# A change to a kernel

A Trainium2 kernel in raw Bass. Each change is traced through the code before it is run; then its result is given, and at the end why.

## The inputs

From the reference program:

~~~python
kernel_name = 'mk_prb_d1_jaxref_r4_b799e8'
~~~

The reference program's inputs, by name, type and shape:

~~~text
L0_attn_x: float32 [16, 1024, 256]
L0_attn_Wq: float32 [256, 256]
L0_attn_bq: float32 [256]
L0_attn_Wk: float32 [256, 256]
L0_attn_bk: float32 [256]
L0_attn_Wv: float32 [256, 256]
L0_attn_bv: float32 [256]
L0_attn_Wo: float32 [256, 256]
L0_attn_bo: float32 [256]
L0_attn_token_positions: int32 [512]
L0_ffn_W_fc: float32 [1024, 256]
L0_ffn_W_proj: float32 [256, 1024]
~~~

## The kernel

This version passes the check below. Parts that the changes do not touch are left out, as marked.

~~~python
from contextlib import ExitStack
import numpy as np
import concourse.bass as bass
from concourse import mybir
F32, F32R, BF16, I32 = mybir.dt.float32, mybir.dt.float32r, mybir.dt.bfloat16, mybir.dt.int32
ALU, ACT, AX = mybir.AluOpType, mybir.ActivationFunctionType, mybir.AxisListType
P = 128
B, S, D = 16, 1024, 256
H, DK, F = 16, 16, 1024
NF = DK // 2
THETA, LN_EPS, SCALE = 10000.0, 1e-5, 1.0 / DK ** 0.5
BETA, THRESHOLD, STEPS = 0.9, 1.0, 5
NT = S // P
G = 512
NG = S // G
KD = D // P
NFT = F // P
NTILE = H // 2
NQUAD = H // 4
VW = DK + 1
MASKED = -1e30
BOUND_HALF = 131 / 256
HEADROOM = 60.0 / SCALE
GAP_LIMIT = (64.0 / SCALE + HEADROOM) / (BOUND_HALF + 0.5)
UNITS = [((0, 0),), ((1, 0), (3, 0)), ((2, 0), (6, 1)), ((0, 1),), ((4, 1),), ((5, 1), (7, 1)), ((1, 1),), ((2, 1),),
         ((3, 1),)]
assert sorted(x for u in UNITS for x in u) == [(kt, g) for kt in range(NT) for g in range(NG) if (g + 1) * G > kt * P]
NU = len(UNITS)
NUNIT = NQUAD * NU
NSLOT = 2
NSTEP = NUNIT // 2
NFC = NG * NFT
HB = 4
def first_query(kt, g):
    return max(kt * P, g * G)
def width(kt, g):
    return (g + 1) * G - first_query(kt, g)
def column(n, seg):
    return sum(width(*x) for x in UNITS[n % NU][:seg])
assert all(column(n, len(UNITS[n])) == G for n in range(NU))
def diagonals(n):
    return [column(n, seg) for seg, (kt, g) in enumerate(UNITS[n % NU]) if kt // (G // P) == g]
RUNS = {2: ((0, 0), (1, 0), (1, 1), (2, 0)), 3: ((3, 0), (4, 0)), 4: ((5, 0), (5, 1), (6, 0)), 5: ((7, 0), (8, 0), (2, 1)),
        6: ((9, 0), (10, 0), (10, 1), (11, 0)), 7: ((12, 0), (13, 0)), 8: ((14, 0), (14, 1), (15, 0)),
        9: ((16, 0), (17, 0), (11, 1))}
RUN_AT = {n + h * NSTEP // 2: [(u + 2 * NU * h, seg) for u, seg in run] for h in range(2) for n, run in RUNS.items()}
WEIGHED = [x for n in sorted(RUN_AT) for x in RUN_AT[n]]
NSEG = len(WEIGHED)
assert len(set(WEIGHED)) == NSEG == NQUAD * sum(map(len, UNITS))
LAST_RUN = RUN_AT.pop(NSTEP)
BUFFER = (0, 1, 2, 3, 4, 0, 1, 3, 4, 0, 1, 2, 3, 0, 1, 0, 3, 0, 1, 0, 2, 3, 4, 0, 1, 3, 4, 0, 1, 2, 3, 0, 1, 0, 3, 1)
NPB = 1 + max(BUFFER)
BEFORE = [max(m for m in range(n - NUNIT, n) if BUFFER[m % NUNIT] == BUFFER[n]) for n in range(NUNIT)]
WEIGHED_BY = [1 + max(n for n, (m, seg) in enumerate(WEIGHED) if m == u) for u in range(NUNIT)]
GROUP_END = {}
for place, (u, seg) in enumerate(WEIGHED):
    GROUP_END[u // NU, UNITS[u % NU][seg][1]] = place + 1
GROUP_START = [0] + list(GROUP_END.values())[:-1]
assert list(GROUP_END) == [(q, g) for q in range(NQUAD) for g in range(NG)]
NUMER_AT = {n: end for n, run in RUN_AT.items() for end in GROUP_END if WEIGHED[GROUP_END[end] - 1] == run[-1]}
NUMER_AT[0] = (NQUAD - 1, NG - 1)
assert len(NUMER_AT) == NQUAD * NG
MASKS_BEFORE = [sum(bool(diagonals(m)) for m in range(n)) for n in range(NUNIT + 1)]
NMASK = MASKS_BEFORE[-1]
V_AT = {0: (0, 1)}
V_EARLY = {1: (2, 3)}
T_AT = {1: (0, 1, 2), 2: (3,)}
QK_AT = {2: ((0, 0), (0, 1)), 3: ((1, 0), (1, 1)), 4: ((2, 0), (2, 1)), 5: ((3, 0), (3, 1))}
O_AT = {3: 0, 4: 1, 5: 2, 6: 3}
NORM_AT = 7
MLP = ({10: 5}, {10: 3}, {6: 0, 7: 1, 8: 2, 9: 4, 11: 7, 12: 8, 13: 10, 14: 11, 15: 13, 16: 14},
       {8: (0,), 9: (1, 2), 10: (4,), 11: (5, 6), 12: (7,), 13: (8, 9), 14: (10,), 15: (11, 12), 16: (13,), 17: (14, 15)},
       {8: 3, 10: 6, 12: 9, 14: 12, 16: 15})
MLP_FIRST = tuple({n: x for n, x in t.items() if (max(x) if isinstance(x, tuple) else x) < NFT} for t in MLP)
MLP_FINAL = ({}, {}, {3: 8, 4: 9, 5: 10, 6: 11, 10: 14, 12: 15},
             {7: (8,), 8: (9,), 9: (10,), 11: (11,), 12: (12,), 13: (13,), 14: (14,), 15: (15,)}, {7: 12, 8: 13})
for tables, items in ((MLP, range(NFC)), (MLP_FIRST, range(NFT)), (MLP_FINAL, range(NFT, NFC))):
    assert sorted([*tables[0].values(), *tables[2].values(), *tables[4].values()]) == list(items)
    assert sorted([*tables[1].values(), *sum(tables[3].values(), ())]) == list(items)
def mlp_of(first, final):
    return MLP_FIRST if first else MLP_FINAL if final else MLP
DIVIDE_LAST, INVERT_LAST, INVERT_AT, DIVIDE_AT = 3, 1, 11, 14
LOW_QK_AT = {4: 0, 5: 1, 6: 2, 7: 3}
SUM_QK_AT = HIGH_QK_AT = {3: 0, 4: 1, 5: 2, 6: 3}
Y0_AT, Y1_AT, Y_FINAL_AT = 12, 17, 15
SPIKES_HERE = {8 + 2 * a + part: (a, part) for a in range(2) for part in range(2)}
SPIKES_FINAL = {16 + a: a for a in range(2)}
SPIKES_NEXT = {14 + 2 * a + part: (a, part) for a in range(2) for part in range(2)}
BIAS_HERE_AT, BIAS_NEXT_AT = 2, 13
STATS_AT = {10: range(0, 4), 11: range(4, 8)}
VAR_AT, ROOT_AT = 11, 12
XN_AT, XN_FIRST = {16: range(0, 4), 17: range(4, 8)}, {13: range(NT)}
def spike_thresholds():
    f = np.float32
    def count(y):
        mem, spikes = f(0), 0
        for _ in range(STEPS):
            reset = f(mem - f(THRESHOLD) > 0)
            mem = f(f(f(BETA) * mem + y) - reset * f(THRESHOLD))
            spikes += bool(mem - f(THRESHOLD) > 0)
        return spikes
    edges = []
    for n in range(1, STEPS + 1):
        lo, hi = f(0), f(2)
        while np.nextafter(lo, hi) < hi:
            mid = f((lo + hi) / f(2))
            mid = mid if lo < mid < hi else np.nextafter(lo, hi)
            lo, hi = (lo, mid) if count(mid) >= n else (mid, hi)
        edges.append(float(lo))
    return edges
def layer_kernel(nc, x, wqk, bqk, wv, bv, wfc, wproj, wo, bo, tables, consts, selectors, out):
    edges = spike_thresholds()
    with ExitStack() as ctx:
        KB = 1024
        def here():
            return (nc.sbuf_base + 31) // 32 * 32
        def sb(name, shape, dt=F32):
            return ctx.enter_context(nc.sbuf_tensor(name, shape, dt))
        def over(name, shape, dt, at):
            return nc.alloc_sbuf_tensor_at(name, shape, dt, offset=at)
        probs_at = here()
        probs = [sb(f"probs{i}", [P, 4, G]) for i in range(NPB)]
# ... lines 123 to 126 left out
        h_at = [rot_at + 4 * KB * n for n in range(HB)]
        h_sq = [over(f"h_sq{i}", [P, G], F32, at) for i, at in enumerate(h_at)]
        h_hi = [over(f"h_hi{i}", [P, G], F32R, at + 2 * KB) for i, at in enumerate(h_at)]
        h_lo = [over(f"h_lo{i}", [P, G], F32R, at) for i, at in enumerate(h_at)]
        y_sb = sb("y_sb", [P, 2, G])
        xn_at = here()
# ... lines 133 to 137 left out
        wqk_hi, wqk_lo = sb("wqk_hi", [P, KD, 4 * P], F32R), sb("wqk_lo", [P, KD, 4 * P], F32R)
        wv_hi, wv_lo = sb("wv_hi", [P, KD, D], F32R), sb("wv_lo", [P, KD, D], F32R)
        wfc_hi, wfc_lo = sb("wfc_hi", [P, KD, F], F32R), sb("wfc_lo", [P, KD, F], F32R)
        wproj_hi, wproj_lo = sb("wproj_hi", [P, NFT, D], F32R), sb("wproj_lo", [P, NFT, D], F32R)
        wo_sb = sb("wo_sb", [P, KD, D])
        table = sb("table", [P, 2, S])
        xT_hi, xT_lo = sb("xT_hi", [P, KD, S], F32R), sb("xT_lo", [P, KD, S], F32R)
        v_sb = sb("v_sb", [P, NT, H, VW])
        attn_at = here()
        attn = sb("attn", [P, KD, S])
        numer_at = here()
        numer = [sb(f"numer{i}", [P, S]) for i in range(2)]
# ... lines 150 to 157 left out
        wqk_in, wv_in, wfc_in, wproj_in = (
            over(n, shape, F32, at) for n, shape, at in (
                ("wqk_in", [P, KD, 4 * P], numer_at), ("wv_in", [P, KD, D], recip_at),
                ("wfc_in", [P, KD, F], attn_at), ("wproj_in", [P, NFT, D], probs_at)))
        sel_in = over("sel_in", [P, 5 * H], F32, probs_at + 8 * KB)
        bv_rep = over("bv_rep", [P, KD, P], F32, probs_at + 16 * KB)
        const = sb("const", [P, 2 * P])
        ident, causal = const[:, 0:P], const[:, P:2 * P]
# ... lines 166 to 168 left out
        bqk_sb, neg_bqk = sb("bqk_sb", [P, 4]), sb("neg_bqk", [P, 4])
        bv_sb, bo_sb = sb("bv_sb", [P, KD]), sb("bo_sb", [P, D])
        stats = sb("stats", [P, NT, 6])
        mean, var, mean_gap, rstd = (sb(n, [P, NT]) for n in ("mean", "var", "mean_gap", "rstd"))
# ... lines 173 to 177 left out
        recip_dram = nc.dram_tensor("recip_dram", [KD, H // KD, S], F32, kind="Internal").ap()
        qk_dram = nc.dram_tensor("qk_dram", [B, 2, 2, 2, P, S], F32, kind="Internal").ap()
        shift_dram = nc.dram_tensor("shift_dram", [B, 2, NTILE, S], F32, kind="Internal").ap()
        acc_dram = nc.dram_tensor("acc_dram", [B, S, D], F32, kind="Internal").ap()
        pair = [ctx.enter_context(nc.psum_tensor(f"pair{i}", [P, 2, G], F32)) for i in range(4)]
        pv_bank = pair[2][:, 0, :]
        bank_a, bank_b, bank_c = pair[2][:, 1, :], pair[3][:, 0, :], pair[3][:, 1, :]
        v_bank = (bank_a, bank_b, bank_c, bank_a)
        xT_bank = (bank_b, bank_c, bank_a, bank_b)
        qk_bank = ((bank_c, bank_a), (bank_b, bank_c), (bank_b, bank_c), (bank_b, bank_c))
        o_bank = (bank_a, bank_a, bank_a, bank_b)
        end_bank = (bank_a, bank_b, bank_c, pair[0][:, 0, :])
        final_bank = (bank_b, bank_c, bank_b, bank_c)
        norm_bank, first_norm_bank = bank_c, pair[1][:, 0, :]
        fc_bank, proj_bank = bank_a, (bank_b, bank_c)
        bias_bank = pair[0][:, 0, 0:D]
        def sem(name):
            return ctx.enter_context(nc.semaphore(name))
        w_in = [sem(f"w_in_{n}") for n in ("qk", "v", "fc", "proj")]
        w_hi, w_lo = ([sem(f"w_{part}_{n}") for n in ("qk", "v", "fc", "proj")] for part in ("hi", "lo"))
        warm = sem("warm")
        consts_in, table_in, bias_in, wo_in = sem("consts_in"), sem("table_in"), sem("bias_in"), sem("wo_in")
        cleared, consts_done = sem("cleared"), sem("consts_done")
        bias_rep, bias_ps, bias_done = sem("bias_rep"), sem("bias_ps"), sem("bias_done")
        x_in = sem("x_in")
        stats_done, var_done = sem("stats_done"), sem("var_done")
        ln_step, vec_step = sem("ln_step"), sem("vec_step")
        rstd_done, xn_done = sem("rstd_done"), sem("xn_done")
        xT_ps, xT_hi_done, xT_lo_done = sem("xT_ps"), sem("xT_hi_done"), sem("xT_lo_done")
        qk_ps, rot_even, rot_done, rot_sum = sem("qk_ps"), sem("rot_even"), sem("rot_done"), sem("rot_sum")
        plane_hi, plane_lo, sq_done = sem("plane_hi"), sem("plane_lo"), sem("sq_done")
        planes_out = [sem("planes_out0"), sem("planes_out1")]
        ring_in = [sem("ring_in0"), sem("ring_in1")]
        v_ps, v_copied = sem("v_ps"), sem("v_copied")
        wo_ps, out_done = sem("wo_ps"), sem("out_done")
        fin_in = [sem(f"fin_in{n}") for n in range(4)]
        out_sent = [sem(f"out_sent{n}") for n in range(4)]
        norm_ps, bound_step, shift_used, gap_done, gap_max, flag_done = (
            sem(n) for n in ("norm_ps", "bound_step", "shift_used", "gap_done", "gap_max", "flag_done"))
        gap_clear, low_done, round_done = sem("gap_clear"), sem("low_done"), sem("round_done")
        shift_out = sem("shift_out")
        max_ps, max_done, max_step = sem("max_ps"), sem("max_done"), sem("max_step")
        exact_done, exact_out = sem("exact_done"), sem("exact_out")
        exact_ring = [sem("exact_ring0"), sem("exact_ring1")]
        fc_ps, relu_done, sq_h, h_hi_done, h_lo_done, proj_done = (
            sem(n) for n in ("fc_ps", "relu_done", "sq_h", "h_hi_done", "h_lo_done", "proj_done"))
        y_copied, spike_step, acc_done = sem("y_copied"), sem("spike_step"), sem("acc_done")
        rs_in, acc_out = ([sem(f"{n}{i}") for i in range(2)] for n in ("rs_in", "acc_out"))
        rs_biased = sem("rs_biased")
        scores_ps, exp_done, mask_done, pv_done = (
            sem(n) for n in ("scores_ps", "exp_done", "mask_done", "pv_done"))
        numer_done = sem("numer_done")
        numer_in = [sem("numer_in0"), sem("numer_in1")]
        denom_in, recip_done = sem("denom_in"), sem("recip_done")
        recip_out, recip_in, attn_done = sem("recip_out"), sem("recip_in"), sem("attn_done")
        NMAX = H * NT
        QMAX = NMAX // NQUAD
        RING_DMAS = 2 * 3 * 2 + 1
        stood = sem("stood")
        def alone(eng, s, value):
            eng.wait_ge(s, value)
            eng.sem_inc(stood, 1)
        block = ctx.enter_context(nc.Block())
        def items_before(b, again):
            return (b + 1) * NFC - (0 if again else NFT)
        def halves_before(b, again):
            return (b + 1) * NG - (0 if again else 1)
        def first_item(b, first, final, again):
            return 0 if first else items_before(b, again) - (NFT if final else 0)
        def half_of(b, g, first, final, again):
            return g if first else halves_before(b, again) + g - (1 if final else 0)
        @block.sync
        def _(sp):
            def rows(t, d):
                return t[d].rearrange("(t p) d -> p t d", p=P)
            sp.dma_start(xn[:, :, :], rows(x, 0)).then_inc(x_in, 16)
            sp.dma_start(const[:, :], consts).then_inc(consts_in, 16)
            sp.dma_start(bqk_sb[:, :], bqk).then_inc(consts_in, 16)
# ... lines 256 to 263 left out
            def load_x(nb, d):
                alone(sp, norm_ps, nb + 1)
                sp.dma_start(xn[:, :, :], rows(x, d)).then_inc(x_in, 16)
            def store_planes(nb, d, u):
                g, is_k = u // 2, u % 2
                alone(sp, plane_hi, nb * 4 + u + 1)
                alone(sp, plane_lo, nb * 4 + u + 1)
                for lo, src in enumerate((planes[u % 2][:, :, :].bitcast(F32), rot_b[u % 2][:, :, :])):
                    sp.dma_start(qk_dram[d, is_k, lo, :, :, g * G:(g + 1) * G].rearrange("e p s -> p e s"), src
                                 ).then_inc(planes_out[u % 2], 16)
            def ring(d, quad, landed):
                slot, tiles = quad % 2, slice(2 * quad, 2 * quad + 2)
                for is_k, dst in enumerate((q_ring, k_ring)):
                    for part in range(3):
                        lo = int(part == (1 if is_k else 2))
                        for eo in range(2):
                            sp.dma_start(dst[2 * part + eo:P:NF, slot, :, :].bitcast(F32),
                                         qk_dram[d, is_k, lo, eo].rearrange("(r t) s -> r t s", t=NTILE)[:, tiles, :]
                                         ).then_inc(landed, 16)
                sp.dma_start(q_ring[6:P:64, slot, :, :].bitcast(F32), shift_dram[d, :, tiles, :]).then_inc(landed, 16)
            def load_ring(b, d, quad, used):
                if used is not None:
                    alone(sp, scores_ps, used)
                ring(d, quad, ring_in[quad % 2])
            def store_shift(d, landed):
                for g in range(NG):
                    sp.dma_start(shift_dram[d].rearrange("h t s -> (h t) s")[:, g * G:(g + 1) * G],
                                 shift[g * H:(g + 1) * H, :].bitcast(F32)).then_inc(landed, 16)
            def load_rs(b, d, g, used, again):
                for a in range(2):
                    if used:
                        alone(sp, acc_out[a], (b * 2 + g + again) * 16)
                    sp.dma_start(rs[a][:, :, :], rows(x, d)[:, 4 * g + 2 * a:4 * g + 2 * a + 2, :]).then_inc(rs_in[a], 16)
            def store_acc(b, d, g, a, again):
                alone(sp, acc_done, (b * 2 + g + again) * 2 + a + 1)
                sp.dma_start(rows(acc_dram, d)[:, 4 * g + 2 * a:4 * g + 2 * a + 2, :], rs[a][:, :, :]
                             ).then_inc(acc_out[a], 16)
            def load_back():
                for a in range(2):
                    alone(sp, acc_out[a], B * 2 * 16)
                    alone(sp, out_sent[2 + a], 16)
                    sp.dma_start(rs[a][:, :, :], rows(out, 0)[:, 4 + 2 * a:6 + 2 * a, :]).then_inc(rs_in[a], 16)
            def store_back():
                for a in range(2):
                    alone(sp, acc_done, B * 4 + a + 1)
                    sp.dma_start(rows(out, 0)[:, 4 + 2 * a:6 + 2 * a, :], rs[a][:, :, :]).then_inc(acc_out[a], 16)
            def load_fin(b, d, again):
                for a in range(2):
                    alone(sp, acc_out[a], (b * 2 + 2 + again) * 16)
                alone(sp, attn_done, b * KD + KD)
                for n in range(4):
                    sp.dma_start(fin[n][:, :, :], rows(acc_dram, d)[:, 2 * n:2 * n + 2, :]).then_inc(fin_in[n], 16)
            def store_out(b, d, n):
                alone(sp, out_done, b * 4 + n + 1)
                sp.dma_start(rows(out, d)[:, 2 * n:2 * n + 2, :], fin[n][:, :, :]).then_inc(out_sent[n], 16)
            def gather(b, quad, last):
                k, base = quad // 2, quad % 2 * 64
                if last and quad % 2 == 0:
                    alone(sp, wo_ps, b * 4)
                alone(sp, numer_done, (b * NQUAD + quad) * 2 + 2)
                sp.dma_start(denom[base // 2:base // 2 + 32, :], numer[quad % 2][DK:P:32, :]).then_inc(denom_in, 16)
                for i in range(4):
                    sp.dma_start(attn[base + DK * i:base + DK * (i + 1), k, :],
                                 numer[quad % 2][32 * i:32 * i + DK, :]).then_inc(numer_in[k], 16)
# ... lines 328 to 340 left out
            def exact(nb, d):
                for quad in range(1, NQUAD):
                    if quad > 1:
                        alone(sp, max_ps, d * (NMAX + 1) + (quad - 1) * QMAX)
                    ring(d, quad, exact_ring[quad % 2])
                alone(sp, exact_done, d + 1)
                store_shift(d, exact_out)
                alone(sp, exact_out, (d + 1) * NG * 16)
                ring(d, 0, exact_ring[0])
# ... lines 350 to 409 left out
            def last_output(b, d, again):
                gather(b, 3, True)
                spread_recip(b, 1, True)
                load_fin(b, d, again)
                for n in range(4):
                    store_out(b, d, n)
                for n in range(4):
                    alone(sp, out_sent[n], (b + 1) * 16)
# ... lines 418 to 428 left out
            with sp.If(loose > 0):
                with sp.Fori(B, 2 * B) as b:
                    sp.sem_inc(round_done, 1)
                    sp.dma_start(xn[:, :, :], rows(x, b - B)).then_inc(x_in, 16)
                    interval(b - 1, False, False, True, False, again=True)
                    exact(b, b - B)
# ... lines 435 to 437 left out
        def _(pool):
            def chained(ins):
                ins.then_inc(ln_step, 1)
            pool.memset(neg_half[:, :], -0.5).then_inc(warm, 1)
            pool.memset(ln_b[:, :], 1.0).then_inc(warm, 1)
# ... lines 443 to 447 left out
            LN_OPS = 5
# ... lines 449 to 462 left out
            def low_weight(n):
                hi, lo, whole = ((wfc_hi, wfc_lo, wfc_in), (wproj_hi, wproj_lo, wproj_in))[n - 2]
                pool.wait_ge(w_hi[n], 1)
                pool.tensor_tensor(lo[:, :, :], whole[:, :, :], hi[:, :, :].bitcast(F32), ALU.subtract).then_inc(w_lo[n], 1)
            def add_bias(b, g, a, again):
                pool.wait_ge(rs_in[a], (b * 2 + g + again + 1) * 16)
                for t in range(2):
                    ins = pool.tensor_tensor(rs[a][:, t, :], rs[a][:, t, :], bo_sb[:, :], ALU.add)
                ins.then_inc(rs_biased, 1)
            def sum_qk(nb, u):
                pool.wait_ge(rot_done, nb * 4 + u + 1)
                pool.tensor_tensor(rot[u % 2][:, :, :], rot[u % 2][:, :, :], rot_b[u % 2][:, :, :], ALU.add
                                   ).then_inc(rot_sum, 1)
            def widest_gap():
                alone(pool, gap_done, B)
                pool.partition_all_reduce(gap_all[:, :], gap[:, :], NG * H, bass.bass_isa.ReduceOp.max
                                          ).then_inc(gap_max, 1)
            def h_low(item, i):
                pool.wait_ge(h_hi_done, item + i + 1)
                pool.tensor_tensor(h_lo[i % HB][:, :], h_sq[i % HB][:, :], h_hi[i % HB][:, :].bitcast(F32),
                                   ALU.subtract).then_inc(h_lo_done, 1)
            def mask(b, n):
                at = diagonals(n)
                alone(pool, exp_done, (b * NUNIT + n) * 2 + 2)
                for m in at:
                    view = probs[BUFFER[n]][:, :, m:m + P]
                    ins = pool.affine_select(view, view, [[0, 4], [1, P]], ALU.is_ge, 0.0, base=0, channel_multiplier=-1)
                ins.then_inc(mask_done, 1)
            def interval(b, att, last, more, norm, first=False, final=False, again=False):
                nb = b + 1
# ... lines 493 to 537 left out
        def _(act):
            def high_xT(tb, n):
                g, k = n // 2, n % 2
                act.wait_ge(xT_ps, tb * 4 + n + 1)
                act.activation(xT_hi[:, k, g * G:(g + 1) * G], xT_bank[n], ACT.Copy).then_inc(xT_hi_done, 1)
            def high_qk(nb, u, tb):
                act.wait_ge(rot_sum, nb * 4 + u + 1)
                if u == 0:
                    act.wait_ge(xT_ps, tb * 4 + 4)
                act.activation(squares[:, u, :, :], rot[u % 2][:, :, :], ACT.Square).then_inc(sq_done, 1)
                if u >= 2:
                    act.wait_ge(planes_out[u % 2], (nb * 2 + 1) * 2 * 16)
                act.activation(planes[u % 2][:, :, :], rot[u % 2][:, :, :], ACT.Copy).then_inc(plane_hi, 1)
            def take_v(b, n):
                act.wait_ge(v_ps, b * 4 + n + 1)
                act.activation(v_sb[:, 2 * n:2 * n + 2, :, 0:DK], v_bank[n].rearrange(
                    "p (t h d) -> p t h d", t=2, d=DK), ACT.Copy).then_inc(v_copied, 1)
            def rectify(nb, item, i):
                if i < 2:
                    act.wait_ge(plane_lo, nb * 4 + 3 + i)
                elif i < HB:
                    act.wait_ge(planes_out[i % 2], (nb * 2 + 2) * 2 * 16)
                else:
                    act.wait_ge(proj_done, item + i - HB + 1)
                act.wait_ge(fc_ps, item + i + 1)
                act.activation(h_sq[i % HB][:, :], fc_bank, ACT.Relu).then_inc(relu_done, 1)
            def weigh(b, n, last):
                before = BEFORE[n]
                if last or before >= 0:
                    act.wait_ge(pv_done, (b + before // NUNIT) * NSEG + WEIGHED_BY[before % NUNIT])
                for pr in range(2):
                    m = 2 * n + pr
                    act.wait_ge(scores_ps, b * 2 * NUNIT + m + 1)
                    act.activation(probs[BUFFER[n]][:, 2 * pr:2 * pr + 2, :], pair[m % NSLOT][:, :, :],
                                   ACT.Exp, scale=SCALE).then_inc(exp_done, 1)
            def high_weight(n):
                hi, whole = ((wqk_hi, wqk_in), (wv_hi, wv_in), (wfc_hi, wfc_in), (wproj_hi, wproj_in))[n]
                act.wait_ge(w_in[n], 16)
                act.activation(hi[:, :, :], whole[:, :, :], ACT.Copy).then_inc(w_hi[n], 1)
            def interval(b, att, last, more, norm, first=False, final=False, again=False):
                nb = b + 1
# ... lines 579 to 623 left out
        def _(dve):
            def low_weight(n):
                hi, lo, whole = ((wqk_hi, wqk_lo, wqk_in), (wv_hi, wv_lo, wv_in))[n]
                dve.wait_ge(w_hi[n], 1)
                dve.tensor_tensor(lo[:, :, :], whole[:, :, :], hi[:, :, :].bitcast(F32), ALU.subtract).then_inc(w_lo[n], 1)
            def small_constants():
                dve.wait_ge(consts_in, 16 * 3)
                dve.tensor_copy(sel[:, :], sel_in[:, :]
                                ).then_inc(consts_done, 1)
                dve.tensor_scalar(neg_bqk[:, :], bqk_sb[:, :], -1.0, None, ALU.mult).then_inc(consts_done, 1)
                dve.memset(gap[:, :], 0.0).then_inc(gap_clear, 1)
            def replicate_bias():
                dve.wait_ge(bias_in, 16 * 2)
                for k in range(KD):
                    dve.tensor_scalar(bv_rep[:, k, :], ident, 0.0, bv_sb[:, k:k + 1], ALU.mult, ALU.add
                                      ).then_inc(bias_rep, 1)
            def whole_bias():
                dve.wait_ge(bias_ps, 1)
                dve.tensor_tensor(bo_sb[:, :], bo_sb[:, :], bias_bank, ALU.add).then_inc(bias_done, 1)
            def statistics(xb, t):
                if t == 0:
                    dve.wait_ge(x_in, xb * 16 + 16)
                dve.bn_stats(stats[:, t, :], xn[:, t, :]).then_inc(stats_done, 1)
# ... lines 647 to 659 left out
            def normalise(xb, t):
                dve.wait_ge(rstd_done, xb + 1)
                dve.tensor_scalar(xn[:, t, :], xn[:, t, :], mean[:, t:t + 1], rstd[:, t:t + 1],
                                  ALU.subtract, ALU.mult).then_inc(xn_done, 1)
            def low_xT(tb, n):
                g, k = n // 2, n % 2
                cols = slice(g * G, (g + 1) * G)
                dve.wait_ge(xT_hi_done, tb * 4 + n + 1)
                dve.tensor_tensor(xT_lo[:, k, cols], xT_bank[n], xT_hi[:, k, cols].bitcast(F32),
                                  ALU.subtract).then_inc(xT_lo_done, 1)
            def rotate(nb, u, eo, used):
                g, is_k = u // 2, u % 2
                cos, sin = (table[:, n, g * G:(g + 1) * G] for n in range(2))
# ... lines 673 to 675 left out
                bank = qk_bank[u][eo]
                dve.wait_ge(qk_ps, nb * 8 + 2 * u + eo + 1)
                if eo == 0:
                    if u < 2 and used is not None:
# ... lines 680 to 682 left out
                    dve.scalar_tensor_tensor(part[:, 0, :], bank, bias, cos, ALU.add, ALU.mult)
                    dve.scalar_tensor_tensor(part[:, 1, :], bank, bias, sin, ALU.add, ALU.mult).then_inc(rot_even, 1)
                else:
                    if u >= 2:
# ... lines 687 to 689 left out
            def low_qk(nb, u):
                dve.wait_ge(plane_hi, nb * 4 + u + 1)
                dve.tensor_tensor(rot_b[u % 2][:, :, :].bitcast(F32R), rot[u % 2][:, :, :], planes[u % 2][:, :, :].bitcast(F32), ALU.subtract
                                  ).then_inc(plane_lo, 1)
            def invert(b, k):
                dve.wait_ge(denom_in, (b * NQUAD + 2 * k + 2) * 16)
                dve.reciprocal(denom[:, :], denom[:, :]).then_inc(recip_done, 1)
            def divide(b, k):
                dve.wait_ge(numer_in[k], (b + 1) * 2 * 4 * 16)
                dve.wait_ge(recip_in, (b * KD + k + 1) * 16)
                dve.tensor_tensor(attn[:, k, :], attn[:, k, :], recip_rows[:, :], ALU.mult).then_inc(attn_done, 1)
            def finish(b, n, banks=o_bank):
                dve.wait_ge(fin_in[n], b * 16 + 16)
                dve.wait_ge(wo_ps, b * 4 + n + 1)
                dve.tensor_tensor(fin[n][:, :, :], banks[n].rearrange("p (t d) -> p t d", d=D), fin[n][:, :, :], ALU.add
                                  ).then_inc(out_done, 1)
            def bound(nb, bank):
                STEPS_HERE = 5
# ... lines 708 to 724 left out
            def raise_flag():
                dve.wait_ge(gap_max, 1)
                dve.tensor_scalar(flag[:, :], gap_all[0:1, :], GAP_LIMIT, None, ALU.is_gt).then_inc(flag_done, 1)
# ... lines 728 to 743 left out
            def activate_h(item, i):
                dve.wait_ge(relu_done, item + i + 1)
                sq, hi = h_sq[i % HB][:, :], h_hi[i % HB][:, :]
                dve.tensor_tensor(sq, sq, sq, ALU.mult).then_inc(sq_h, 1)
                dve.wait_ge(sq_h, item + i + 1)
                dve.tensor_copy(hi, sq).then_inc(h_hi_done, 1)
            def spikes(half, added, a, stages, biased=None):
                base = (half * 2 + a) * STEPS
                y = y_sb[:, a, :]
                for s in stages:
                    if s == 0:
                        dve.wait_ge(y_copied, half * 2 + a + 1)
                        dve.wait_ge(acc_done, added)
                        dve.tensor_scalar(count[:, :], y, edges[s], None, ALU.is_gt).then_inc(spike_step, 1)
# ... lines 758 to 761 left out
                    else:
# ... lines 763 to 767 left out
                        dve.scalar_tensor_tensor(
                            rs[a][:, :, :], count[:, :].rearrange("p (t d) -> p t d", d=D), 1.0 / STEPS,
                            rs[a][:, :, :], ALU.mult, ALU.add).then_inc(acc_done, 1)
            def take_y(half, last_item):
                dve.wait_ge(proj_done, last_item + 1)
                for a in range(2):
                    dve.tensor_copy(y_sb[:, a, :], proj_bank[a]).then_inc(y_copied, 1)
            def take_numer(b, quad, g, last):
                dve.wait_ge(pv_done, b * NSEG + GROUP_END[quad, g])
                if g == 0 and quad % 2 == 0 and (last or quad):
                    dve.wait_ge(numer_in[0 if quad else 1], (b * 2 + quad) * 4 * 16)
                    dve.wait_ge(denom_in, (b * NQUAD + quad) * 16)
                dve.tensor_copy(numer[quad % 2][:, g * G:(g + 1) * G], pv_bank).then_inc(numer_done, 1)
            def interval(b, att, last, more, norm, first=False, final=False, again=False, bare=False):
# ... lines 782 to 785 left out
                for n in range(NSTEP):
# ... lines 787 to 840 left out
                    if more and n == Y0_AT:
                        take_y(half_of(b, 0, first, final, again), item + NFT - 1)
                    if (more or final) and n in expand_late:
                        activate_h(item, expand_late[n])
# ... lines 845 to 849 left out
            def last_output(b):
                take_numer(b, *NUMER_AT[0], True)
                invert(b, 1)
                divide(b, 1)
                for n in range(4):
                    finish(b, n, end_bank)
# ... lines 856 to 875 left out
                with dve.Fori(B, 2 * B) as b:
                    alone(dve, round_done, b - B + 1)
                    for t in range(NT):
                        statistics(b + 1, t)
                    variance(b + 1)
                    for t in range(NT):
                        normalise(b + 1, t)
                    interval(b - 1, False, False, True, False, again=True)
                    exact(b, b - B)
                    interval(b, True, False, False, False, again=True)
                    last_output(b)
        @block.tensor
        def _(pe):
            def split_product(bank, parts):
                for n, (lhsT, rhs) in enumerate(parts):
                    ins = pe.matmul(bank, lhsT, rhs, start=n == 0, stop=n == len(parts) - 1)
                return ins
            def transpose(b, tb, n, att):
                g, k = n // KD, n % KD
                pe.wait_ge(xn_done, tb * NT + 4 * g + 4)
                if n < 3 and att:
                    pe.wait_ge(v_copied, b * 4 + n + 2)
                if n == 3:
                    pe.wait_ge(xT_lo_done, tb * 4 + 1)
                for t in range(4):
                    ins = pe.transpose(xT_bank[n][:, t * P:(t + 1) * P], xn[:, 4 * g + t, k * P:(k + 1) * P], ident)
                ins.then_inc(xT_ps, 1)
            def query_key(nb, u, eo, tb):
                g, is_k = u // 2, u % 2
                cols = slice(g * G, (g + 1) * G)
                if u == 0:
                    pe.wait_ge(xT_lo_done, tb * 4 + 2 + eo)
                elif (u, eo) == (1, 0):
                    pe.wait_ge(xT_lo_done, tb * 4 + 4)
                elif u == 1:
                    pe.wait_ge(rot_even, nb * 4 + 1)
                elif eo:
                    pe.wait_ge(rot_done, nb * 4 + u)
                else:
                    pe.wait_ge(rot_even, nb * 4 + u)
                m = slice((2 * is_k + eo) * P, (2 * is_k + eo + 1) * P)
                parts = [p for k in range(KD) for p in (
                    (wqk_hi[:, k, m], xT_hi[:, k, cols]), (wqk_lo[:, k, m], xT_hi[:, k, cols]),
                    (wqk_hi[:, k, m], xT_lo[:, k, cols]))]
                split_product(qk_bank[u][eo], parts).then_inc(qk_ps, 1)
            def values(b, n, again):
                if n == 0:
                    pe.wait_ge(relu_done, items_before(b, again))
                elif n < 3:
                    pe.wait_ge(y_copied, halves_before(b, again) * 2 + n - 2)
                else:
                    pe.wait_ge(v_copied, b * 4 + 1)
                for a in range(2):
                    t = 2 * n + a
                    cols = slice(t * P, (t + 1) * P)
                    parts = [p for k in range(KD) for p in (
                        (xT_hi[:, k, cols], wv_hi[:, k, :]), (xT_hi[:, k, cols], wv_lo[:, k, :]),
                        (xT_lo[:, k, cols], wv_hi[:, k, :]))]
                    ins = split_product(v_bank[n][:, a * D:(a + 1) * D], parts)
                ins.then_inc(v_ps, 1)
            def multiply_out(bank, b, n):
                for a in range(2):
                    t = 2 * n + a
                    ins = split_product(bank[:, a * D:(a + 1) * D],
                                        [(attn[:, k, t * P:(t + 1) * P], wo_sb[:, k, :]) for k in range(KD)])
                ins.then_inc(wo_ps, 1)
            def output(b, n, more, final):
                if n == 0:
                    pe.wait_ge(attn_done, (b + 1) * KD)
                if final:
                    if n < 2:
                        pe.wait_ge(xT_lo_done, (b + 2) * 4 + 4)
                    else:
                        pe.wait_ge(out_done, b * 4 + n - 1)
                    multiply_out(final_bank[n], b, n)
                    return
                if n == 0:
                    pe.wait_ge(rot_done, (b + 2) * 4 + 1)
                elif n < 3:
                    pe.wait_ge(out_done, b * 4 + n)
                else:
                    pe.wait_ge(rot_even, (b + 2) * 4 + 4)
                multiply_out(o_bank[n], b, n)
            def norms(nb, bank):
                pe.wait_ge(rot_done, nb * 4 + 4)
                pe.wait_ge(sq_done, nb * 4 + 4)
                for rows, w, u, first, end in (
                        (0, by_one[0], 0, True, False), (32, by_one_twice, 1, True, True), (64, by_one[1], 3, True, True),
                        (0, by_one[1], 2, False, True)):
                    for eo in range(2):
                        ins = pe.matmul(bank[rows:rows + 32, :], w, squares[:, u, eo, :], start=first and eo == 0,
                                        stop=end and eo == 1, skip_group_check=True)
                ins.then_inc(norm_ps, 1)
            def exact(nb, d):
                flat = pair[0][:, :, :].rearrange("p a q -> p (a q)")
                for m in range(NMAX):
                    h, qt = m // NT, m % NT
                    quad, tile, rows = h // 4, h // 2 % 2, slice(64 * (h % 2), 64 * (h % 2) + 64)
                    slot = quad % 2
                    if m == 0:
# ... lines 976 to 980 left out
                    for g in range(qt * P // G + 1):
                        w = min(G, (qt + 1) * P - g * G)
                        ins = pe.matmul(flat[:, g * G:g * G + w], q_ring[rows, slot, tile, qt * P:(qt + 1) * P],
                                        k_ring[rows, slot, tile, g * G:g * G + w], start=True, stop=True)
                    ins.then_inc(max_ps, 1)
                pe.wait_ge(max_done, (d + 1) * NMAX)
                for t in range(NT // NG):
                    for g in range(NG):
                        ins = pe.matmul(pair[0][0:NG * H, 0, t * P:(t + 1) * P], row_max[:, g * (NT // NG) + t, :], ident,
                                        start=g == 0, stop=g == NG - 1)
                ins.then_inc(max_ps, 1)
                alone(pe, exact_ring[0], (d + 1) * 2 * RING_DMAS * 16)
            def expand(b, nb, item, i, last, final):
                g, f = i // NFT, i % NFT
                cols, m = slice(g * G, (g + 1) * G), slice(f * P, (f + 1) * P)
                if final and i == NFT:
                    pe.wait_ge(xT_lo_done, nb * 4 + 4)
                elif i:
                    pe.wait_ge(relu_done, item + i)
                elif last:
                    pe.wait_ge(out_done, (b - 1) * 4 + 3)
                else:
                    pe.wait_ge(rot_done, nb * 4 + 1)
                parts = [p for k in range(KD) for p in (
                    (wfc_hi[:, k, m], xT_hi[:, k, cols]), (wfc_lo[:, k, m], xT_hi[:, k, cols]),
                    (wfc_hi[:, k, m], xT_lo[:, k, cols]))]
                split_product(fc_bank, parts).then_inc(fc_ps, 1)
            def contract(b, nb, item, i, last, first, final):
                g, f = i // NFT, i % NFT
                hi, lo = h_hi[i % HB], h_lo[i % HB]
                pe.wait_ge(h_lo_done, item + i + 1)
                for half in range(2):
                    if final and f == 0:
                        pe.wait_ge(out_done, (b - 1) * 4 + half + 3)
                    elif i == 0:
                        if half and first:
                            pe.wait_ge(rot_done, nb * 4 + 4)
                        elif half:
                            pe.wait_ge(shift_used, nb + 1)
                        elif last:
                            pe.wait_ge(out_done, (b - 1) * 4 + 4)
                        else:
                            pe.wait_ge(rot_even, nb * 4 + 4)
                    elif f == 0:
                        pe.wait_ge(y_copied, item // NFT * 2 + half + 1)
                    for a in range(2):
                        t = 2 * half + a
                        cols = slice(t * P, (t + 1) * P)
                        for n, (h, w) in enumerate(((hi, wproj_hi), (hi, wproj_lo), (lo, wproj_hi))):
                            ins = pe.matmul(proj_bank[half][:, a * D:(a + 1) * D], h[:, cols], w[:, f, :],
                                            start=f == 0 and n == 0 and a == 0, stop=f == NFT - 1 and n == 2,
                                            skip_group_check=True)
                ins.then_inc(proj_done, 1)
            def scores(b, n, last):
                quad = n // NU
                slot = quad % 2
                if n % NU == 0:
                    pe.wait_ge(ring_in[slot], (b * 2 + quad // 2 + 1) * RING_DMAS * 16)
                for pr in range(2):
                    m = 2 * n + pr
                    if m >= NSLOT or last:
                        pe.wait_ge(exp_done, b * 2 * NUNIT + m - NSLOT + 1)
                    for seg, (kt, g) in enumerate(UNITS[n % NU]):
                        to, q0 = column(n, seg), first_query(kt, g)
                        for half in range(2):
                            rows = slice(64 * half, 64 * half + 64)
                            ins = pe.matmul(pair[m % NSLOT][:, half, to:to + width(kt, g)],
                                            k_ring[rows, slot, pr, kt * P:(kt + 1) * P],
                                            q_ring[rows, slot, pr, q0:(g + 1) * G], start=True, stop=True)
                    ins.then_inc(scores_ps, 1)
            def weigh(b, place, last):
                n, seg = WEIGHED[place]
                quad, (kt, g) = n // NU, UNITS[n % NU][seg]
                at, q0, end = column(n, seg), first_query(kt, g), GROUP_END[quad, g]
                pe.wait_ge(exp_done, b * 2 * NUNIT + 2 * n + 2)
                if diagonals(n):
                    pe.wait_ge(mask_done, b * NMASK + MASKS_BEFORE[n + 1])
                if quad == 0:
                    pe.wait_ge(v_copied, b * 4 + kt // 2 + 1)
                if place in GROUP_START and (place or last):
                    pe.wait_ge(numer_done, b * NQUAD * NG + quad * NG + g)
                for i in range(4):
                    ins = pe.matmul(pv_bank[32 * i:32 * i + VW, q0 - g * G:G], v_sb[:, kt, 4 * quad + i, :],
                                    probs[BUFFER[n]][:, i, at:at + width(kt, g)], start=place in GROUP_START,
                                    stop=place + 1 == end, skip_group_check=True)
                ins.then_inc(pv_done, 1)
            def run(b, segments, last):
                for x in segments:
                    weigh(b, WEIGHED.index(x), last)
            def interval(b, att, last, more, norm, first=False, final=False, again=False):
                nb = b + 1
                tb = nb + again
                item = first_item(b, first, final, again)
                expand_early, contract_early, expand_at, contract_at, expand_late = mlp_of(first, final)
                for n in range(NSTEP):
                    if att:
                        scores(b, 2 * n, last)
                    if last and n == 0:
                        run(b - 1, LAST_RUN, last)
                    if att and n in RUN_AT:
                        run(b, RUN_AT[n], last)
                    for m in V_EARLY.get(n, ()) if att else ():
                        values(b, m, again)
                    if (more or final) and n in expand_early:
                        expand(b, nb, item, expand_early[n], last, final)
                    if (more or final) and n in contract_early:
                        contract(b, nb, item, contract_early[n], last, first, final)
                    if att:
                        scores(b, 2 * n + 1, last)
                    for m in V_AT.get(n, ()) if att else ():
                        values(b, m, again)
                    for m in T_AT.get(n, ()) if more or final else ():
                        transpose(b, tb, m, att)
                    for u, eo in QK_AT.get(n, ()) if more else ():
                        if first and (u, eo) == (0, 0):
                            pe.wait_ge(w_lo[0], 1)
                        query_key(nb, u, eo, tb)
                    if last and n in O_AT:
                        output(b - 1, O_AT[n], more, final)
                    if more and n == NORM_AT and not first:
                        norms(nb, norm_bank)
                    if (more or final) and n in expand_at:
                        if first and expand_at[n] == 0:
                            pe.wait_ge(w_lo[2], 1)
                        expand(b, nb, item, expand_at[n], last, final)
                    if first and n == NORM_AT + 1:
                        norms(nb, first_norm_bank)
                    for i in contract_at.get(n, ()) if more or final else ():
                        if first and i == 0:
                            pe.wait_ge(w_lo[3], 1)
                        contract(b, nb, item, i, last, first, final)
                    if (more or final) and n in expand_late:
                        expand(b, nb, item, expand_late[n], last, final)
                    if first and n == 12:
                        pe.wait_ge(wo_in, 16)
                        pe.wait_ge(bias_rep, KD)
                        split_product(bias_bank, [(bv_rep[:, k, :], wo_sb[:, k, :]) for k in range(KD)]
                                      ).then_inc(bias_ps, 1)
            def last_output(b):
                run(b, LAST_RUN, True)
                pe.wait_ge(attn_done, (b + 1) * KD)
                for n in range(4):
                    multiply_out(end_bank[n], b, n)
            pe.wait_ge(consts_in, 16 * 3)
# ... lines 1125 to 1144 left out
def rotary_tables():
    inv_freq = (np.float32(1.0) / np.float32(THETA) ** (np.arange(0, DK, 2, dtype=np.float32) / np.float32(DK))).astype(np.float32)
    angles = np.arange(S, dtype=np.float32)[None, :] * inv_freq[:, None]
    rows = np.tile(np.repeat(np.arange(NF), NTILE), 2)
    return np.stack([np.cos(angles), np.sin(angles)]).astype(np.float32)[:, rows, :]
def fixed_masks():
    i = np.arange(P)
    ident = (i[:, None] == i[None, :]).astype(np.float32)
    causal = np.where(i[None, :] <= i[:, None], 0.0, MASKED).astype(np.float32)
    head = i // 64 * NTILE + i % NTILE
    mine = (head[:, None] == np.arange(H)[None, :]).astype(np.float32)
    zero = np.zeros_like(mine)
    sel = [zero, mine, zero, mine, mine]
    return np.concatenate([ident, causal], axis=1), np.concatenate(sel, axis=1)
def kernel(**inputs):
    import concourse.bacc as _bacc
    from concourse.bass_utils import run_bass_kernel_spmd as _run
    a = {n.split("_", 1)[1]: np.ascontiguousarray(inputs[n]) for n in inputs}
    half, freq, tile = (v.ravel() for v in np.meshgrid(np.arange(2), np.arange(NF), np.arange(NTILE), indexing="ij"))
# ... lines 1164 to 1181 left out
    for name, v in laid.items():
        v = np.ascontiguousarray(v)
        arrays[f"in_{name}"] = v
        args.append(nc.dram_tensor(f"in_{name}", v.shape, mybir.dt.from_np(v.dtype), kind="ExternalInput").ap())
    args.append(nc.dram_tensor("out", (B, S, D), F32, kind="ExternalOutput").ap())
# ... lines 1187 to 1190 left out
~~~

## The check

Each version is built for the chip and then run in the instruction-level simulator with its race detector on. The run must end, and the outputs must be finite and agree with the reference within bounds. A version can fail by a data race, a semaphore race, a deadlock, NaN or inf, wrong values, a read of memory that it has not written, or a refusal by the build. The simulator fills memory that was never written with NaN and refuses most reads of bytes that still belong to an earlier tile.

## Change 1, to the kernel above

~~~diff
--- before.py
+++ after.py
@@ -66,6 +66,7 @@
 V_EARLY = {1: (2, 3)}
 T_AT = {1: (0, 1, 2), 2: (3,)}
 QK_AT = {2: ((0, 0), (0, 1)), 3: ((1, 0), (1, 1)), 4: ((2, 0), (2, 1)), 5: ((3, 0), (3, 1))}
+QK_PAIR_AT = {n: pairs[0][0] for n, pairs in QK_AT.items()}
 O_AT = {3: 0, 4: 1, 5: 2, 6: 3}
 NORM_AT = 7
 MLP = ({10: 5}, {10: 3}, {6: 0, 7: 1, 8: 2, 9: 4, 11: 7, 12: 8, 13: 10, 14: 11, 15: 13, 16: 14},
@@ -900,24 +901,28 @@
                 for t in range(4):
                     ins = pe.transpose(xT_bank[n][:, t * P:(t + 1) * P], xn[:, 4 * g + t, k * P:(k + 1) * P], ident)
                 ins.then_inc(xT_ps, 1)
-            def query_key(nb, u, eo, tb):
+            def half_rows(n):
+                return slice(n % 2 * P // 2, (n % 2 + 1) * P // 2)
+            def query_key(nb, u, tb):
                 g, is_k = u // 2, u % 2
                 cols = slice(g * G, (g + 1) * G)
                 if u == 0:
-                    pe.wait_ge(xT_lo_done, tb * 4 + 2 + eo)
-                elif (u, eo) == (1, 0):
+                    pe.wait_ge(xT_lo_done, tb * 4 + 3)
+                elif u == 1:
                     pe.wait_ge(xT_lo_done, tb * 4 + 4)
-                elif u == 1:
                     pe.wait_ge(rot_even, nb * 4 + 1)
-                elif eo:
+                else:
                     pe.wait_ge(rot_done, nb * 4 + u)
-                else:
-                    pe.wait_ge(rot_even, nb * 4 + u)
-                m = slice((2 * is_k + eo) * P, (2 * is_k + eo + 1) * P)
-                parts = [p for k in range(KD) for p in (
-                    (wqk_hi[:, k, m], xT_hi[:, k, cols]), (wqk_lo[:, k, m], xT_hi[:, k, cols]),
-                    (wqk_hi[:, k, m], xT_lo[:, k, cols]))]
-                split_product(qk_bank[u][eo], parts).then_inc(qk_ps, 1)
+                turns = [(w, x, k, turn) for k in range(KD) for w, x in (
+                    (wqk_hi, xT_hi), (wqk_lo, xT_hi), (wqk_hi, xT_lo)) for turn in range(2)]
+                for n, (w, x, k, turn) in enumerate(turns):
+                    for eo in range(2):
+                        rows = half_rows(eo + turn)
+                        m = slice((2 * is_k + eo) * P, (2 * is_k + eo + 1) * P)
+                        ins = pe.matmul(qk_bank[u][eo], w[rows, k, m], x[rows, k, cols], start=n == 0,
+                                        stop=n == len(turns) - 1, skip_group_check=True)
+                        if n == len(turns) - 1:
+                            ins.then_inc(qk_ps, 1)
             def values(b, n, again):
                 if n == 0:
                     pe.wait_ge(relu_done, items_before(b, again))
@@ -1023,13 +1028,15 @@
                             pe.wait_ge(rot_even, nb * 4 + 4)
                     elif f == 0:
                         pe.wait_ge(y_copied, item // NFT * 2 + half + 1)
-                    for a in range(2):
-                        t = 2 * half + a
-                        cols = slice(t * P, (t + 1) * P)
-                        for n, (h, w) in enumerate(((hi, wproj_hi), (hi, wproj_lo), (lo, wproj_hi))):
-                            ins = pe.matmul(proj_bank[half][:, a * D:(a + 1) * D], h[:, cols], w[:, f, :],
-                                            start=f == 0 and n == 0 and a == 0, stop=f == NFT - 1 and n == 2,
-                                            skip_group_check=True)
+                for a in range(2):
+                    for n, (h, w) in enumerate(((hi, wproj_hi), (hi, wproj_lo), (lo, wproj_hi))):
+                        for turn in range(2):
+                            for half in range(2):
+                                rows = half_rows(half + turn)
+                                t = 2 * half + a
+                                ins = pe.matmul(proj_bank[half][:, a * D:(a + 1) * D], h[rows, t * P:(t + 1) * P],
+                                                w[rows, f, :], start=f == 0 and n == 0 and a == 0 and turn == 0,
+                                                stop=f == NFT - 1 and n == 2 and turn == 1, skip_group_check=True)
                 ins.then_inc(proj_done, 1)
             def scores(b, n, last):
                 quad = n // NU
@@ -1091,10 +1098,10 @@
                         values(b, m, again)
                     for m in T_AT.get(n, ()) if more or final else ():
                         transpose(b, tb, m, att)
-                    for u, eo in QK_AT.get(n, ()) if more else ():
-                        if first and (u, eo) == (0, 0):
+                    if more and n in QK_PAIR_AT:
+                        if first and QK_PAIR_AT[n] == 0:
                             pe.wait_ge(w_lo[0], 1)
-                        query_key(nb, u, eo, tb)
+                        query_key(nb, QK_PAIR_AT[n], tb)
                     if last and n in O_AT:
                         output(b - 1, O_AT[n], more, final)
                     if more and n == NORM_AT and not first:
~~~

### Trace

1. The hunks, in order.
 - Tables: `QK_PAIR_AT` is derived from `QK_AT` and holds the first u of each step: {2: 0, 3: 1, 4: 2, 5: 3}.
 - `half_rows` is new. `query_key(nb, u, tb)` now makes both halves eo of one u, merges their waits (`xT_lo_done`, `rot_even`, `rot_done`), cuts the 128-row contraction into two 64-row parts, and alternates the banks `qk_bank[u][0]` and `[1]`. It increments `qk_ps`.
 - `contract` does both halves' waits first, then matmuls in the order a, product, turn, half, on `proj_bank` = (bank_b, bank_c). It increments `proj_done`.
 - `interval` on the tensor queue calls `query_key` once per u.

2. Rows and shapes. `slice(n % 2 * P // 2, (n % 2 + 1) * P // 2)` gives 0:64 for n = 0 and 64:128 for n = 1; n = 2 (eo 1, turn 1) gives 0:64 again. For eo 0 the two turns take 0:64 then 64:128; for eo 1 they take 64:128 then 0:64. Every (product, k) pair therefore adds all 128 rows exactly once into each bank. Operands are `w[rows, k, m]` [64, 128] and `x[rows, k, cols]` [64, 512], with a [128, 512] output of one 2 KiB bank. In `contract`, `h[rows, t*P:(t+1)*P]` is [64, 128] and `w[rows, f, :]` is [64, 256]. Both operands always start at the same partition, 0 or 64. `scores` already makes matmuls from 64-row slices of the rings, so such a slice is a known legal form. The operands remain F32R tensors, and nobody else's bytes are read.

3. Start flags in `query_key`. `turns` has 2·3·2 = 12 entries. At n = 0 each of the two banks gets start=True over all 128 output partitions and 512 columns; entries 1 to 11 add. At n = 11 each bank gets stop. The two open groups lie in different banks, so one start does not clear the other's bits.

4. Start flags in `contract`. Start is set at f = 0, a = 0, n = 0, turn = 0, once for half 0 (rows 0:64) and once for half 1 (rows 64:128), in banks b and c. The bits of each whole bank are cleared there. The first matmul of a = 1 (columns 256:512) comes later without start, finds clear bits and overwrites; its turn 1 adds. A middle trip, f = 3, has no start and adds everywhere. At f = 7 the last product's turn 1 has stop. The Trainium skill's PSUM page states this idiom: one start per bank, later groups on disjoint columns.

5. Can two row tiles write one bank together? The same page warns that different row tiles writing one bank at once collide. The issue order in `query_key` is bank A rows 0:64, bank B rows 64:128, A rows 64:128, B rows 0:64, A rows 0:64. The adjacent pair that can overlap (A low, B high) uses two banks. The next matmul, A high, needs the row group that B high occupies. The TensorE page says that matmuls start and end in program order, so A low has ended by the time B high has. The same holds for B low after A high, and at the next product's A low, which needs B low's rows. In `contract` the pattern is identical with half in place of eo, and a change of a keeps it. At the edges, full-height matmuls need all row groups; `scores` writes pair 0 and 1 banks, not a, b or c. The overlap is ruled out by row occupancy, not by a semaphore. A checker that demands a semaphore between row tiles of one bank would object; that stays a residual risk.

6. Waits for u = 0. Banks are (c, a). The old waits were `xT_lo_done` +2 for c and +3 for a; the new one is +3 for both. Bank c's transpose 1 is read through count 2, and bank a's transpose 2 through count 3. The g = 0 operands need n = 0 and 1. All are covered.

7. Does that stronger wait close a cycle? The first `qk_ps` of u = 0 now needs `low_xT(2)`. If the vector queue put `rotate(nb, 0, 0)` ahead of `low_xT(tb, 2)`, it would hang. That order is in the part of the vector `interval` left out. What is printed: `T_AT` puts transposes 0 to 2 at step 1 and the u = 0 product at step 2.

8. u = 1: banks (b, c). Bank b was transpose 3's, covered by `xT_lo_done` +4; bank c was u = 0's even half, covered by `rot_even` +1. Both waits are kept, now together. Neither depends on a u = 1 product, since both `qk_ps` increments of u = 0 are already issued. The even product formerly needed +4 too, so `low_xT(3)` must already precede `rotate(nb, 1, 0)`, and the u = 0 rotation comes before it by nature.

9. u = 2 and 3: banks (b, c) after (b, c). The new wait is `rot_done` at nb·4+u alone. The odd rotation's end covers bank c directly. Does it cover the even read of bank b? The even rotation has two reads of `bank`, and only the second carries `.then_inc(rot_even, 1)`; the old even wait therefore already relied on a later vector instruction covering an earlier one. The ScalarE/VectorE queues are strict FIFO by the PSUM page, and the odd rotation is called after the even one, though parts of `rotate` are left out. For u = 2, `rot_done` +2 needs `qk_ps` nb·8+4, which u = 1 has posted, so no cycle arises.

10. `qk_ps` counts. At n = 11, eo 0 increments, then eo 1: nb·8+2u+1, then +2. `rotate` waits for `nb * 8 + 2 * u + eo + 1`, the same pairing. While the vector engine reads bank A after the first increment, only B's last matmul can remain, in another bank. In-order completion makes the single increment valid for all of A's earlier matmuls.

11. `contract`'s merged waits. For i = 0 in a normal interval these are `out_done` (b-1)·4+4 (`rot_even` nb·4+4 where `last` is false) and `shift_used` nb+1; for the first interval `rot_even` +4 and `rot_done` +4; for the final one `out_done` +3 and +4; for f = 0 later, both `y_copied` counts. Formerly half 0's matmuls ran between them, but nothing is signalled until the `proj_done` at the end, so no other engine can depend on that interleaving. A cycle here would have existed before. The last `ins` is half 1, a 1, turn 1, the last issued; half 0's last matmul completes before it, and `take_y` and the reuse of `h_lo` through `proj_done` are covered.

12. The call site. `if first and QK_PAIR_AT[n] == 0` still waits `w_lo[0]` before the first product. One call per u gives two increments, so nb·8 per batch is unchanged. `exact` and the repeat rounds call the same path with `again`, through `tb`.

13. Values. The sums have the same terms in another order with fp32 accumulation; the differences are of rounding size, as in the old three-product order.

14. Weighing. No certain fault appears. The riskiest new access is a bank written in turn from two row tiles; the alternation `half_rows(eo + turn)` with in-order matmuls closes it. What remains is a checker that is stricter about row tiles, or the unseen place of `low_xT(2)` (a hang). The forecast is a pass.

Verdict before the run: it passes the check (chance of passing: 74 in 100).

### Result

The version failed with a data race.

~~~text
PsumBankConflict: PSUM bank conflict (core 0): PE WRITE(pair3) and the earlier PE WRITE(pair3) both use PSUM bank 7, partitions 0-31, and nothing orders them: the earlier instruction is PE instruction #17 and engine PE is only synchronized with PE instructions through #12. PSUM collision: two Tensor Engine matmuls from different row tiles (stationary operands at SBUF partitions 0 and 64, tiling mode 64x128) write the same PSUM bank quadrant (partitions 0-127 and 0-127) without ordering. The PE array runs different row tiles of one tiling mode concurrently; on trn2 this is NRT error 1004 (PSUM_COLLISION) at 4 or more fp32 columns per matmul and silently wrong sums at 1-2 columns.
Prior Instruction I-7441 :  PE Matmult wait:S[xT_lo_done]>=3 out=[dt.float32@pair3_set+512:[[1024, 128], [1, 512]]] in=[dt.float32r@xT_hi_set:[[2048, 64], [1, 512]], dt.float32r@wqk_hi_set:[[1024, 64], [1, 128]]] start_tensor_calc=True stop_tensor_calc=False tile_size=(64, 128) tile_position=(0, 0) 
Current Instruction I-7443 :  PE Matmult out=[dt.float32@pair3_set+512:[[1024, 128], [1, 512]]] in=[dt.float32r@xT_hi_set+131072:[[2048, 64], [1, 512]], dt.float32r@wqk_hi_set+65536:[[1024, 64], [1, 128]]] start_tensor_calc=False stop_tensor_calc=False tile_size=(64, 128) tile_position=(64, 0) 
~~~

## Trying a fix

The message names two writes of bank 7, `pair3` at +512: `bank_c`, which is `qk_bank[0][0]`. I-7441, PE instruction #17, is n = 0, eo 0 on rows 0:64; I-7443 is n = 1, eo 0 on rows 64:128, and PE is synchronized only through #12. `rows = half_rows(eo + turn)` with `turn` innermost put them there. Step 5 saw the pair but trusted completion order, which does not order writes of overlapping row tiles. `contract` slips alike at every turn, and also between items, since an item ends half 0 on rows 64:128 and the next begins on 0:64. Making `turn` outermost leaves one switch per call, where a semaphore wait must stand; waiting at every turn would undo the pairing. Adding `i` to the row choice removes the switch between items.

~~~diff
--- before.py
+++ after.py
@@ -229,4 +229,5 @@
             sem(n) for n in ("scores_ps", "exp_done", "mask_done", "pv_done"))
         numer_done = sem("numer_done")
+        qk_turn, proj_turn = sem("qk_turn"), sem("proj_turn")
         numer_in = [sem("numer_in0"), sem("numer_in1")]
         denom_in, recip_done = sem("denom_in"), sem("recip_done")
@@ -914,7 +915,9 @@
                 else:
                     pe.wait_ge(rot_done, nb * 4 + u)
-                turns = [(w, x, k, turn) for k in range(KD) for w, x in (
-                    (wqk_hi, xT_hi), (wqk_lo, xT_hi), (wqk_hi, xT_lo)) for turn in range(2)]
+                turns = [(w, x, k, turn) for turn in range(2) for k in range(KD) for w, x in (
+                    (wqk_hi, xT_hi), (wqk_lo, xT_hi), (wqk_hi, xT_lo))]
                 for n, (w, x, k, turn) in enumerate(turns):
+                    if n == len(turns) // 2:
+                        pe.wait_ge(qk_turn, nb * 4 + u + 1)
                     for eo in range(2):
                         rows = half_rows(eo + turn)
@@ -924,4 +927,6 @@
                         if n == len(turns) - 1:
                             ins.then_inc(qk_ps, 1)
+                    if n == len(turns) // 2 - 1:
+                        ins.then_inc(qk_turn, 1)
             def values(b, n, again):
                 if n == 0:
@@ -1029,13 +1034,17 @@
                     elif f == 0:
                         pe.wait_ge(y_copied, item // NFT * 2 + half + 1)
-                for a in range(2):
-                    for n, (h, w) in enumerate(((hi, wproj_hi), (hi, wproj_lo), (lo, wproj_hi))):
-                        for turn in range(2):
+                for turn in range(2):
+                    if turn:
+                        pe.wait_ge(proj_turn, item + i + 1)
+                    for a in range(2):
+                        for n, (h, w) in enumerate(((hi, wproj_hi), (hi, wproj_lo), (lo, wproj_hi))):
                             for half in range(2):
-                                rows = half_rows(half + turn)
+                                rows = half_rows(half + turn + i)
                                 t = 2 * half + a
                                 ins = pe.matmul(proj_bank[half][:, a * D:(a + 1) * D], h[rows, t * P:(t + 1) * P],
                                                 w[rows, f, :], start=f == 0 and n == 0 and a == 0 and turn == 0,
                                                 stop=f == NFT - 1 and n == 2 and turn == 1, skip_group_check=True)
+                    if not turn:
+                        ins.then_inc(proj_turn, 1)
                 ins.then_inc(proj_done, 1)
             def scores(b, n, last):
~~~

Each bank now sees one row tile until PE has waited for the last matmul of the first turn; consecutive items meet on the same row tile, and reuse between products already waits for the vector engine. The counts follow `rot_done` (four per nb) and `proj_done` (one per item), and each increment is issued before its wait. Starts still come first in each bank. Two more semaphores, and left-out vector order behind the merged waits, remain as risks; a pass is likely. Chance of passing: 85 in 100.

The patched version passed the check.

The run confirms that no two row tiles meet unordered in a bank under the checker; it was not run on a chip. The patch cures the fault in both functions, but no run tested the `contract` hunk alone. It gives up overlap across the one switch in each call. The cause's "waiting at every turn would undo the pairing" is too strong: the two matmuls of a turn would still use two banks unordered, though with far more waits.

## Why change 1 failed

The deciding rule is in the message, and the Trainium skill's PSUM page agrees: different row tiles must not access one bank at the same time, and software must synchronise them. In these two functions the earlier kernel used full 128-row contractions, so one row tile.

On a chip the page measures error 1004 or wrong sums for such writes. Whether the bank_a matmul between would separate these two is not run and not settled.

The trace in hindsight. Step 5 met the exact pair and closed it: "The overlap is ruled out by row occupancy, not by a semaphore." It assumed that A high cannot write until B high has ended, because both use rows 64:128. The TensorE page says that one matmul's drain overlaps the next one's fill, so occupying a row group is not a completion order. Setting the missing wait beside the warning that the step itself cited would have given a race.

Step 2 leaned on `scores` for 64-row slices. That is sound for legality, but there `pair[m % NSLOT][:, half, ...]` gives each row tile its own bank, a contrast that should have raised the alarm. Step 5 also carried the closure over to `contract` and did not look from one item to the next; within a half the only wait printed there in `contract`, `h_lo_done`, is not on the earlier item's matmuls. Step 14 named the right access as riskiest, then rested on the same closure. Step 12 also errs, without bearing on the failure, where it says that `exact` calls the same path with `again`: the tensor queue's `exact(nb, d)` takes no `again`, and its printed lines issue matmuls of their own without a call of `query_key`.

To carry over. When matmuls from different row tiles of one tiling mode write the same quadrant of one PSUM bank, whether they add or overwrite, look for a semaphore wait or an explicit drain that covers the earlier writes at every place where the row tile changes, between loop items too. Alternating banks or program order on the tensor queue is not accepted in its place.
